# A change to a kernel

A Trainium2 kernel in raw Bass. Each change is traced through the code before it is run; then its result is given, and at the end why.

## The inputs

The reference program's inputs, by name, type and shape:

~~~text
L0_attn_x: float32 [16, 512, 256]
L0_attn_norm_w: float32 [256]
L0_attn_norm_b: float32 [256]
L0_attn_in_proj_w: float32 [1288, 256]
L0_attn_conv_w: float32 [768, 4]
L0_attn_conv_b: float32 [768]
L0_attn_dt_bias: float32 [8]
L0_attn_A_log: float32 [8]
L0_attn_D: float32 [8]
L0_attn_rms_w: float32 [512]
L0_attn_out_proj_w: float32 [256, 512]
L0_ffn_tile_sigs: float32 [8, 256]
L0_ffn_W: float32 [8, 256, 256]
L0_ffn_b: float32 [8, 256]
~~~

## The kernel

This version passes the check below. Parts that the changes do not touch are left out, as marked.

~~~python
import concourse.bass as bass
from concourse import mybir
from contextlib import ExitStack
import numpy as np
P = 128
SEQS, SEQ, DM = 16, 512, 256
TOK = SEQS * SEQ
NCH = TOK // P
CPS = SEQ // P
KT = DM // P
H, HD, NST = 8, 64, 128
DI = H * HD
ZT = DI // P
XT = (DI + 2 * NST) // P
DPROJ = 2 * DI + 2 * NST + H
TAPS = 4
E = 8
FT = NCH + E
FG = 8
EPS = 1e-5
WS = 64.0
PARTS = 3
def program(nc, x, norm_w, norm_b, in_proj_w, conv_w, conv_b, dt_bias, A_log, D, rms_w, out_proj_w,
            tile_sigs, ffn_W, ffn_b, out):
    fp32, fp16, bf16, i32 = mybir.dt.float32, mybir.dt.float16, mybir.dt.bfloat16, mybir.dt.int32
    ACT, ALU, AX = mybir.ActivationFunctionType, mybir.AluOpType, mybir.AxisListType
    xT_d = nc.dram_tensor("xT_scratch", (SEQS, P, 2 * KT * SEQ), fp16).ap()
    cs_d = nc.dram_tensor("cs_scratch", (PARTS * H, TOK), bf16).ap()
    sorted_d = nc.dram_tensor("sorted_scratch", (FT * P, DM), fp32).ap()
    gate_d = nc.dram_tensor("gate_scratch", (FT * P, DM), fp32).ap()
    x_g = x.rearrange("b (c p) d -> b p c d", p=P)
    out_g = out.rearrange("b (c p) d -> b p c d", p=P)
    ctx = ExitStack()
    with ctx:
        def sem(name):
            return ctx.enter_context(nc.semaphore(name))
        def sbuf(stack, name, shape, dt=fp32):
            return stack.enter_context(nc.sbuf_tensor(name, shape, dt))
        bankL = ctx.enter_context(nc.psum_tensor("bankL", [P, 2 * 512], fp32))
        bank = [ctx.enter_context(nc.psum_tensor(f"bank{i}", [P, 512], fp32)) for i in range(6)]
        ident = sbuf(ctx, "ident", [P, P])
        ident_b = sbuf(ctx, "ident_b", [P, P], bf16)
        wz = sbuf(ctx, "w_in", [P, 2, KT, DPROJ], fp16)
        wo = sbuf(ctx, "w_out", [P, ZT, DM])
# ... lines 45 to 53 left out
        dt_all = sbuf(ctx, "dt_all", [P, NCH, H])
# ... lines 55 to 120 left out
        high_stack.close()
        low_stack.close()
        xT = sbuf(ctx, "xT", [P, 2, 2, KT, SEQ], fp16)
        vraw = sbuf(ctx, "vraw", [P, XT, TAPS - 1 + SEQ])
        xc = sbuf(ctx, "xc", [P, 2, XT, SEQ])
        sz = sbuf(ctx, "sz", [P, 2, CPS, DI])
        Em = sbuf(ctx, "Em", [P, 2, H, P])
        xsT = sbuf(ctx, "xsT", [P, 2, DI])
        Xdt = sbuf(ctx, "Xdt", [P, 2, DI])
        Xw = sbuf(ctx, "Xw", [P, 2, DI])
        xD = sbuf(ctx, "xD", [P, 2, DI])
        BT = sbuf(ctx, "BT", [P, NST])
        S = sbuf(ctx, "S", [P, DI])
        Sd = sbuf(ctx, "Sd", [P, DI])
        yo = sbuf(ctx, "yo", [P, DI])
        y = sbuf(ctx, "y", [P, 2, DI])
        ysq = sbuf(ctx, "ysq", [P, DI])
        ssq = sbuf(ctx, "ssq", [P, CPS])
        ms = sbuf(ctx, "ms", [P, CPS])
        rstd = sbuf(ctx, "rstd", [P, CPS])
        yT = sbuf(ctx, "yT", [P, ZT, P])
        xin = sbuf(ctx, "xin", [P, 2, CPS, DM])
        gin = sbuf(ctx, "gin", [P, 2, CPS, DM])
        gidx = sbuf(ctx, "gidx", [P, 2, CPS], i32)
        xn = sbuf(ctx, "xn", [P, CPS, DM])
        fo = sbuf(ctx, "fo", [P, 2, DM])
        ob = sbuf(ctx, "ob", [P, CPS, DM])
        csl = sbuf(ctx, "csl", [32, 2, SEQ], bf16)
        csr = sbuf(ctx, "csr", [32, 2, H, CPS, P], bf16)
        w_loaded, small_loaded, fw_loaded = sem("w_loaded"), sem("small_loaded"), [sem("fw_loaded0"), sem("fw_loaded1")]
        fb_loaded, fw_split, fstep, fw_ready, st_ready = (sem(n) for n in ("fb_loaded", "fw_split", "ffn_weight_step", "fw_ready", "st_ready"))
        te_ready, vraw_ready = sem("te_ready"), sem("vraw_ready")
        const_ready, pstep = sem("const_ready"), sem("pool_setup_step")
        wtr_done, wtr_evac = sem("wtr_done"), sem("wtr_evac")
        wlink, bias_mm, nb_ready = sem("setup_vector_step"), sem("bias_mm"), sem("nb_ready")
# ... lines 156 to 164 left out
        csp_ready, csT_done, csT_evac, cs_stored = (sem(n) for n in ("csp_ready", "csT_done", "csT_evac", "cs_stored"))
        oh_ready, rank_mm, pos_ready = (sem(n) for n in ("oh_ready", "rank_mm", "pos_ready"))
        sx_loaded = [sem(f"sx_loaded{r}") for r in range(4)]
        scattered = [sem(f"scattered{r}") for r in range(4)]
        ft_loaded = [sem(f"ft_loaded{r}") for r in range(FG)]
        fT_done, fhi, flo, fmm, fsilu = (sem(n) for n in ("fT_done", "ffn_hi", "ffn_lo", "ffn_mm", "ffn_silu"))
        g_stored = [sem(f"g_stored{r}") for r in range(4)]
        main_const = sem("main_const")
        xT_loaded = [sem(f"xT_loaded{b}") for b in range(2)]
        cs_loaded = [sem(f"cs_loaded{b}") for b in range(2)]
        xin_loaded = [sem(f"xin_loaded{b}") for b in range(2)]
# ... lines 176 to 178 left out
        xsT_done, xsT_evac, L_done, exp_done, B_done, B_evac, G_done = (sem(n) for n in (
            "xsT_done", "xsT_evac", "L_done", "exp_done", "B_done", "B_evac", "G_done"))
        yoff_done, yd_done, snew_done, yT_done, yT_evac, o_done = (sem(n) for n in (
            "yoff_done", "yd_done", "snew_done", "yT_done", "yT_evac", "o_done"))
        X_ready, M_ready, yo_ready, y_raw, S_ready, fin_step = (sem(n) for n in (
            "X_ready", "M_ready", "yo_ready", "y_raw", "S_ready", "fin_step"))
        Xw_ready, xD_ready, Sd_ready, yD_ready, gated, sq_done, ms_ready, rstd_ready, gidx_ready, xn_done = (sem(n) for n in (
            "Xw_ready", "xD_ready", "Sd_ready", "yD_ready", "gated", "sq_done", "ms_ready", "rstd_ready", "gidx_ready", "xn_done"))
        out_stored = sem("out_stored")
        NW = 11
        wcols = [(i * P, min(P, DPROJ - i * P)) for i in range(NW)]
        N_SMALL = 16 * 11
# ... lines 191 to 194 left out
        def _(sp):
# ... lines 196 to 216 left out
            def first_pass(q, more):
                for r in range(4):
                    j = 4 * q + r
                    sp.wait_ge(xn_ready, j + 1)
                    if more:
                        sp.dma_start(xg[:, r, :, :], x_g[j + 4]).then_inc(x_loaded[r], 16)
                    sp.wait_ge(lo_ready, j + 1)
                    sp.dma_start(xT_d[j], xTs[:, r % 2, :, :, :].rearrange("p a k t -> p (a k t)")).then_inc(xT_stored[r % 2], 16)
# ... lines 225 to 227 left out
            def rows(g, r, q):
                if q is not None:
                    sp.wait_ge(scattered[r], 16 * CPS * q)
                sp.dma_start(sx[:, r, :, :].rearrange("p c d -> p (c d)"),
                             xn_all[:, bass.ts(g, CPS), :].rearrange("p c d -> p (c d)")).then_inc(sx_loaded[r], 16)
                sp.dma_start(idx[:, r, :], pos_all[:, bass.ts(g, CPS)]).then_inc(sx_loaded[r], 16)
            sp.wait_ge(pos_ready, 1)
            for g in range(4):
                rows(g, g, None)
            with sp.Fori(1, SEQS // 4) as q:
                for r in range(4):
                    rows(4 * q + r, r, q)
            for r in range(4):
                sp.wait_ge(scattered[r], 16 * SEQS)
            for r in range(FG):
                sp.dma_start(ft[:, r, :], sorted_d[r * P:(r + 1) * P, :]).then_inc(ft_loaded[r], 16)
            def expert_io(q, more):
                for r in range(FG):
                    n = FG * q + r
                    if more:
                        sp.wait_ge(fT_done, n + 1)
                        sp.dma_start(ft[:, r, :], sorted_d.rearrange("(n p) d -> n p d", p=P)[n + FG]).then_inc(ft_loaded[r], 16)
                    sp.wait_ge(fsilu, n + 1)
                    sp.dma_start(gate_d.rearrange("(n p) d -> n p d", p=P)[n], gt[:, r % 4, :]).then_inc(g_stored[r % 4], 16)
            with sp.Fori(0, FT // FG - 1) as q:
                expert_io(q, True)
            expert_io(FT // FG - 1, False)
            for r in range(4):
                sp.wait_ge(g_stored[r], 16 * (FT // 4))
            sp.wait_ge(main_const, 2)
            def load_seq(s, b):
                sp.dma_start(xT[:, b, :, :, :].rearrange("p a k t -> p (a k t)"), xT_d[s]).then_inc(xT_loaded[b], 16)
            def load_rest(s, b):
                sp.dma_start(xin[:, b, :, :], x_g[s]).then_inc(xin_loaded[b], 16)
                src = cs_d.rearrange("r (s t) -> s r t", t=SEQ)[s]
                sp.dma_start(csl[0:PARTS * H, b, :], src).then_inc(cs_loaded[b], 16)
                sp.dma_start(csr[PARTS * H:PARTS * (H + 1), b, :, :, :].rearrange("o h c l -> o h (c l)"),
                             src.rearrange("(o h) t -> o h t", h=H)).then_inc(cs_loaded[b], 16)
            load_rest(0, 0)
            def main_io(s, b, first, last):
                if not last:
                    if not first:
                        sp.wait_ge(fin_step, 12 * s)
                    load_rest(s + 1, 1 - b)
                    sp.wait_ge(inproj_done, 10 * (s + 1))
                    if not isinstance(s, int) or s < SEQS - 2:
                        load_seq(s + 2, b)
                if not first:
                    sp.wait_ge(fin_step, 12 * s)
                    sp.dma_start(out_g[s - 1], ob[:, :, :]).then_inc(out_stored, 16)
            main_io(0, 0, True, False)
            with sp.Fori(0, SEQS // 2 - 2) as p:
# ... lines 280 to 288 left out
        def _(pool):
            steps = [0]
            def link(ins):
                steps[0] += 1
                ins.then_inc(pstep, 1)
                pool.wait_ge(pstep, steps[0])
# ... lines 295 to 329 left out
            def roots(q):
                for r in range(4):
                    pool.wait_ge(var_ready, 4 * q + r + 1)
                    pool.tensor_tensor(rs2[:, r % 2, :, :], var2[:, r % 2, :, :], mhalf[:, :].rearrange("p (c k) -> p c k", k=2), ALU.pow).then_inc(rs_ready, 1)
# ... lines 334 to 339 left out
            def scatter(q):
                for r in range(4):
                    pool.wait_ge(sx_loaded[r], 32 * (q + 1))
                    pool.sem_inc(scatter_go, 1)
                    for c in range(CPS):
                        pool.indirect_dma_start(out=sorted_d, out_offset=bass.IndirectOffsetOnAxis(ap=idx[:, r, c:c + 1], axis=0),
                                                in_=sx[:, r, c, :], in_offset=None).then_inc(scattered[r], 16)
            pool.wait_ge(zero_written, 16 * (FT // 4))
            with pool.Fori(0, SEQS // 4) as q:
                scatter(q)
            for r in range(4):
                pool.wait_ge(g_stored[r], 16 * (FT // 4))
            pool.memset(csl[:, :, :], 1.0).then_inc(main_const, 1)
            def x_products(s, c):
                n = 4 * s + c
                hb = lambda a: a.unsqueeze(2).to_broadcast([P, H, HD])
                xs3 = xsT[:, c % 2, :].rearrange("p (h d) -> p h d", d=HD)
                pool.wait_ge(xsT_evac, n + 1)
                if c < CPS - 1:
                    pool.tensor_tensor(Xw[:, c % 2, :].rearrange("p (h d) -> p h d", d=HD), xs3, hb(w_of(w_all, n)), ALU.mult).then_inc(Xw_ready, 1)
                pool.tensor_tensor(xD[:, c % 2, :].rearrange("p (h d) -> p h d", d=HD), xs3, hb(D_bc[:, :]), ALU.mult).then_inc(xD_ready, 1)
                if c in (1, 2):
                    pool.wait_ge(S_ready, 3 * s + c)
                    pool.tensor_tensor(Sd[:, :].rearrange("p (h d) -> p h d", d=HD), S[:, :].rearrange("p (h d) -> p h d", d=HD),
                                       hb(w_of(tot_all, n)), ALU.mult).then_inc(Sd_ready, 1)
            def root(n, c):
                pool.wait_ge(sq_done, n + 1)
                pool.tensor_tensor(ms[:, c:c + 1], ssq[:, c:c + 1], epsc[:, :], ALU.add).then_inc(ms_ready, 1)
                pool.wait_ge(ms_ready, n + 1)
                pool.tensor_tensor(rstd[:, c:c + 1], ms[:, c:c + 1], mhalf[:, 0:1], ALU.pow).then_inc(rstd_ready, 1)
            def gather(s, b, chunks, fin):
                if chunks[0] == 0:
                    if fin is not None:
                        pool.wait_ge(fin_step, fin)
                    pool.tensor_copy(gidx[:, b, :], pos_all[:, bass.ts(s, CPS)]).then_inc(gidx_ready, 1)
                    pool.wait_ge(gidx_ready, s + 1)
                    pool.sem_inc(gather_go, 1)
                for c in chunks:
                    pool.indirect_dma_start(out=gin[:, b, c, :], out_offset=None, in_=gate_d,
                                            in_offset=bass.IndirectOffsetOnAxis(ap=gidx[:, b, c:c + 1], axis=0)).then_inc(g_loaded[b], 16)
            def main(s, b, first, more):
                for c in range(CPS):
                    n = 4 * s + c
                    if not (first and c == 0):
                        root(n - 1, (c - 1) % CPS)
                    pool.wait_ge(y_raw, n + 1)
                    if c > 0:
                        pool.tensor_tensor(y[:, c % 2, :], y[:, c % 2, :], xD[:, c % 2, :], ALU.add).then_inc(yD_ready, 1)
                        pool.wait_ge(yD_ready, 3 * s + c)
                    if c == 0:
                        pool.wait_ge(sz_ready, s + 1)
                        pool.wait_ge(inproj_evac, 10 * (s + 1))
                    pool.tensor_tensor(y[:, c % 2, :], y[:, c % 2, :], sz[:, b, c, :], ALU.mult).then_inc(gated, 1)
                    if c < CPS - 1:
                        x_products(s, c + 1)
                    elif more:
                        x_products(s + 1, 0)
                    if more and c > 0:
                        gather(s + 1, 1 - b, ((), (0,), (1,), (2, 3))[c], None if first else 12 * s)
            gather(0, 0, (0, 1, 2, 3), None)
            x_products(0, 0)
            main(0, 0, True, True)
            with pool.Fori(0, SEQS // 2 - 1) as p:
                main(2 * p + 1, 1, False, True)
                main(2 * p + 2, 0, False, True)
            main(SEQS - 1, 1, False, False)
            root(NCH - 1, CPS - 1)
        @block.scalar
        def _(act):
# ... lines 409 to 422 left out
            def highs(q):
                for r in range(4):
                    j = 4 * q + r
                    act.wait_ge(T_done, j + 1)
                    act.wait_ge(xT_stored[r % 2], 16 * (2 * q + r // 2 + 1))
                    for k in range(KT):
                        act.activation(xTs[:, r % 2, 0, k, :], bank[2 * (r % 2) + k][:, :], ACT.Copy).then_inc(hi_ready, 1)
                    act.wait_ge(st_ready, j + 1)
                    for c in range(CPS):
                        last = act.activation(row_of(xn_all, 4 * j + c), xg[:, r, c, :], ACT.Identity, bias=st_of(norm_st, 4 * j + c, 1),
                                              scale=st_of(norm_st, 4 * j + c, 0))
                    last.then_inc(xn_ready, 1)
# ... lines 435 to 465 left out
            def silu_x(s, b):
                act.wait_ge(conv_step, 18 * (s + 1))
                act.activation(xc[:, b, :, :], xc[:, b, :, :], ACT.Silu).then_inc(xc_ready, 1)
            def silu_z(s, b):
                act.wait_ge(inproj_evac, 10 * s + XT + 2)
                act.activation(sz[:, b, 0:2, :], sz[:, b, 0:2, :], ACT.Silu).then_inc(sz_ready, 1)
            act.wait_ge(xT_loaded[0], 16)
            for s in range(2):
# ... lines 474 to 476 left out
                silu_x(s, s)
            def split_hi(n, r):
                act.wait_ge(fT_done, n + 1)
                act.activation(fxT[:, r % 4, 0, :, :], f_in(r).rearrange("p (k t) -> p k t", k=KT), ACT.Copy).then_inc(fhi, 1)
            def experts(q, more, first):
                for r in range(FG):
                    n = FG * q + r
                    if more or r < FG - 2:
                        split_hi(n + 2, (r + 2) % FG)
                    act.wait_ge(fmm, n + 1)
                    if not (first and r < 4):
                        act.wait_ge(g_stored[r % 4], 16 * (2 * q + r // 4))
                    act.activation(gt[:, r % 4, :], f_out(r), ACT.Silu, scale=1.0 / WS).then_inc(fsilu, 1)
            split_hi(0, 0)
            split_hi(1, 1)
            experts(0, True, True)
            with act.Fori(1, FT // FG - 1) as q:
                experts(q, True, False)
            experts(FT // FG - 1, False, False)
            act.wait_ge(main_const, 2)
            for r in range(4):
                act.wait_ge(g_stored[r], 16 * (FT // 4))
            def front(n, c):
                act.wait_ge(L_done, n + 1)
                act.activation(Em[:, c % 2, :, :].rearrange("p h l -> p (h l)"), bankL[:, :], ACT.Exp).then_inc(exp_done, 1)
                act.wait_ge(xsT_done, n + 1)
                act.activation(xsT[:, c % 2, :], bank[2][:, :], ACT.Copy).then_inc(xsT_evac, 1)
            def main(s, b, first, more, more2):
                for c in range(CPS):
                    n = 4 * s + c
                    now = units(c, b, first, more, more2)
                    if c < CPS - 1 or more:
                        front(n + 1, (c + 1) % CPS)
                    if c == 2 and now:
                        silu_z(s + 1, 1 - b)
                    for ds, bb, u in now:
                        evac(s + ds, bb, u, False)
                    if c == 0:
                        if not first:
                            act.wait_ge(fin_step, 12 * s)
                        act.wait_ge(xin_loaded[b], 8 * (s - b) + 16)
                    act.activation(xn[:, c, :], xin[:, b, c, :], ACT.Identity, bias=st_of(norm_st, n, 1), scale=st_of(norm_st, n, 0)).then_inc(xn_done, 1)
                    act.wait_ge(gated, n + 1)
                    act.activation(ysq[:, :], y[:, c % 2, :], ACT.Square, scale=float(DI ** -0.5), accum_out=ssq[:, c:c + 1]).then_inc(sq_done, 1)
                    act.wait_ge(yT_done, n + 1)
                    act.activation(yT[:, :, :].rearrange("p k t -> p (k t)"), bank[2][:, :], ACT.Copy).then_inc(yT_evac, 1)
                    if c == 2 and now:
                        silu_x(s + 1, 1 - b)
            front(0, 0)
            main(0, 0, True, True, True)
            with act.Fori(0, SEQS // 2 - 2) as p:
                main(2 * p + 1, 1, False, True, True)
                main(2 * p + 2, 0, False, True, True)
            main(SEQS - 3, 1, False, True, True)
            main(SEQS - 2, 0, False, True, False)
            main(SEQS - 1, 1, False, False, False)
        @block.vector
        def _(dve):
            steps = [0]
            def wl(ins):
                steps[0] += 1
                ins.then_inc(wlink, 1)
                dve.wait_ge(wlink, steps[0])
            fs = [0]
            def fl(ins):
                fs[0] += 1
                ins.then_inc(fstep, 1)
                dve.wait_ge(fstep, fs[0])
# ... lines 545 to 576 left out
            def moments(r, q):
                dve.wait_ge(x_loaded[r], 16 * (q + 1))
                for c in range(CPS):
                    last = nc.vector.bn_stats(bst[:, r % 2, c, :], xg[:, r, c, :])
                last.then_inc(stats, 1)
            def low(j, r):
                dve.wait_ge(hi_ready, 2 * (j + 1))
                for k in range(KT):
                    last = nc.vector.tensor_tensor(xTs[:, r % 2, 1, k, :], bank[2 * (r % 2) + k][:, :], xTs[:, r % 2, 0, k, :], ALU.subtract)
                last.then_inc(lo_ready, 1)
            def scores(j, r):
                dve.wait_ge(sc_done, j + 1)
                nc.vector.tensor_copy(sd_all[:, bass.ts(j, CPS), :], bankL[:, (r % 2) * 512:(r % 2) * 512 + CPS * 2 * H].rearrange(
                    "p (c k) -> p c k", k=2 * H)).then_inc(sd_ready, 1)
# ... lines 591 to 624 left out
            def link(ins):
                vs[0] += 1
                ins.then_inc(vstep, 1)
                dve.wait_ge(vstep, vs[0])
# ... lines 629 to 701 left out
            def conv(s, b, g, part):
                for tap, i in ((1, 0), (1, 1), (2, 0), (2, 1), (3, 0), (3, 1))[3 * part:3 * part + 3]:
                    m = 2 * g + i
                    if tap == 1:
                        dve.wait_ge(tap0, 6 * s + m + 1)
                    else:
                        dve.wait_ge(conv_step, 18 * s + 6 * g + 2 * (tap - 2) + i + 1)
                    nc.vector.scalar_tensor_tensor(xc[:, b, m, :], vraw[:, m, TAPS - 1 - tap:TAPS - 1 - tap + SEQ],
                                                   cw[:, m, TAPS - 1 - tap:TAPS - tap], xc[:, b, m, :], ALU.mult, ALU.add).then_inc(conv_step, 1)
            dve.wait_ge(cs_stored, 16)
            dve.wait_ge(zero_written, 16 * (FT // 4))
            nc.vector.memset(vraw[:, :, 0:TAPS - 1], 0.0).then_inc(vraw_ready, 1)
            dve.wait_ge(vraw_ready, 1)
            for s in range(2):
                for g in range(3):
                    for part in range(2):
                        conv(s, s, g, part)
            def lows(q):
                for r in range(FG):
                    n = FG * q + r
                    dve.wait_ge(fhi, n + 1)
                    nc.vector.tensor_tensor(fxT[:, r % 4, 1, :, :], f_in(r).rearrange("p (k t) -> p k t", k=KT),
                                            fxT[:, r % 4, 0, :, :], ALU.subtract).then_inc(flo, 1)
            with dve.Fori(0, FT // FG) as q:
                lows(q)
            for r in range(4):
                dve.wait_ge(g_stored[r], 16 * (FT // 4))
            for b in range(2):
                last = nc.vector.tensor_copy(csr[0:PARTS * H, b, :, :, :], blk[:, :, :].unsqueeze(2).to_broadcast([PARTS * H, H, CPS, P]))
            last.then_inc(main_const, 1)
            def finish(s, b, c):
                n = 4 * s + c
                i = c % 2
                dve.wait_ge(o_done, n + 1)
                dve.wait_ge(rstd_ready, n + 1)
                dve.wait_ge(xn_done, n + 1)
                if c == 0:
                    dve.wait_ge(g_loaded[b], 32 * (s - b) + 64)
                    dve.wait_ge(xin_loaded[b], 8 * (s - b) + 16)
                    if not (isinstance(s, int) and s == 0):
                        dve.wait_ge(out_stored, 16 * s)
                nc.vector.scalar_tensor_tensor(fo[:, i, :], bank[5][:, 0:DM], rstd[:, c:c + 1], xn[:, c, :], ALU.mult, ALU.add).then_inc(fin_step, 1)
                dve.wait_ge(fin_step, 3 * n + 1)
                nc.vector.tensor_tensor(fo[:, i, :], fo[:, i, :], gin[:, b, c, :], ALU.mult).then_inc(fin_step, 1)
                dve.wait_ge(fin_step, 3 * n + 2)
                nc.vector.tensor_tensor(ob[:, c, :], fo[:, i, :], xin[:, b, c, :], ALU.add).then_inc(fin_step, 1)
            h3 = lambda a: a.rearrange("p (h d) -> p h d", d=HD)
            hb = lambda a: a.unsqueeze(2).to_broadcast([P, H, HD])
            def front(n, c):
                dve.wait_ge(exp_done, n + 1)
                dve.wait_ge(B_done, n + 1)
                nc.vector.scalar_tensor_tensor(Em[:, c % 2, :, :], Em[:, c % 2, :, :], 1.0, bank[3][:, 0:P].unsqueeze(1).to_broadcast([P, H, P]),
                                               ALU.min, ALU.mult).then_inc(M_ready, 1)
                nc.vector.tensor_copy(BT[:, :], bank[3][:, P:2 * P]).then_inc(B_evac, 1)
                dve.wait_ge(xsT_evac, n + 1)
                nc.vector.tensor_tensor(h3(Xdt[:, c % 2, :]), h3(xsT[:, c % 2, :]), hb(w_of(dt_all, n)), ALU.mult).then_inc(X_ready, 1)
            def main(s, b, first, more):
                for c in range(CPS):
                    n = 4 * s + c
                    if c > 0:
                        dve.wait_ge(yoff_done, 3 * s + c)
                        nc.vector.tensor_tensor(h3(yo[:, :]), h3(bank[5][:, :]), hb(w_of(ea_all, n)), ALU.mult).then_inc(yo_ready, 1)
                        dve.wait_ge(yd_done, n + 1)
                        dve.wait_ge(yo_ready, 3 * s + c)
                        nc.vector.tensor_tensor(y[:, c % 2, :], bank[4][:, :], yo[:, :], ALU.add).then_inc(y_raw, 1)
                    else:
                        dve.wait_ge(yd_done, n + 1)
                        dve.wait_ge(xD_ready, n + 1)
                        nc.vector.tensor_tensor(y[:, c % 2, :], bank[4][:, :], xD[:, c % 2, :], ALU.add).then_inc(y_raw, 1)
                    if c < CPS - 1:
                        dve.wait_ge(snew_done, 3 * s + c + 1)
                        if c == 0:
                            nc.vector.tensor_copy(S[:, :], bank[5][:, :]).then_inc(S_ready, 1)
                        else:
                            dve.wait_ge(Sd_ready, 2 * s + c)
                            nc.vector.tensor_tensor(S[:, :], bank[5][:, :], Sd[:, :], ALU.add).then_inc(S_ready, 1)
                    nxt = c < CPS - 1 or more
                    conv_now = more and c < 3 and not first
                    late = c == CPS - 1
                    if late and not first_chunk(first, c):
                        finish(s, b, c - 1)
                    if nxt:
                        front(n + 1, (c + 1) % CPS)
                    if conv_now:
                        conv(s + 1, 1 - b, c, 0)
                        if c == 2:
                            conv(s + 1, 1 - b, c, 1)
                    if not late and not first_chunk(first, c):
                        if c == 0:
                            finish(s - 1, 1 - b, CPS - 1)
                        else:
                            finish(s, b, c - 1)
                    if conv_now and c < 2:
                        conv(s + 1, 1 - b, c, 1)
            front(0, 0)
            main(0, 0, True, True)
            with dve.Fori(0, SEQS // 2 - 1) as p:
                main(2 * p + 1, 1, False, True)
                main(2 * p + 2, 0, False, True)
            main(SEQS - 1, 1, False, False)
            finish(SEQS - 1, 1, CPS - 1)
        @block.tensor
        def _(pe):
# ... lines 805 to 835 left out
            def scores(j, r):
                pe.wait_ge(lo_ready, j + 1)
                for c in range(CPS):
                    o = (r % 2) * 512 + c * 2 * H
                    terms = [(xTs[:, r % 2, a, k, c * P:(c + 1) * P], w[:, k, :]) for k in range(KT) for a, w in ((0, mhi), (1, mhi), (0, mlo))]
                    for i, (lhs, rhs) in enumerate(terms):
                        last = mm(bankL[:, o:o + 2 * H], lhs, rhs, start=(i == 0), stop=(i == len(terms) - 1))
                last.then_inc(sc_done, 1)
            def first_pass(q, first):
                for r in range(4):
                    j = 4 * q + r
                    if not (first and r == 0):
                        scores(j - 1, (r - 1) % 4)
                    pe.wait_ge(x1_ready, j + 1)
                    for c in range(CPS):
                        for k in range(KT):
                            last = tr(bank[2 * (r % 2) + k][:, c * P:(c + 1) * P], x1g[:, r % 2, c, k * P:(k + 1) * P], ident[:, :])
                    last.then_inc(T_done, 1)
# ... lines 854 to 896 left out
            def transposes(n, r, q):
                pe.wait_ge(ft_loaded[r], 16 * (q + 1))
                for k in range(KT):
                    last = tr(f_in(r)[:, k * P:(k + 1) * P], ft[:, r, k * P:(k + 1) * P], ident[:, :])
                last.then_inc(fT_done, 1)
            def experts(q, more, first):
                word = nc.tensor.value_load(te[0:1, bass.ds(q, 1)], min_val=0, max_val=E ** FG - 1)
                for r in range(FG):
                    n = FG * q + r
                    if r < FG - 2:
                        transposes(n + 2, r + 2, q)
                    elif more:
                        transposes(n + 2, r + 2 - FG, q + 1)
                    e = (word >> (3 * r)) & (E - 1)
                    pe.wait_ge(flo, n + 1)
                    if not (first and r < 4):
                        pe.wait_ge(fsilu, n - 3)
                    o = f_out(r)
                    mm(o, pick[:, :], fb[:, bass.ds(e, 1), :].rearrange("p e d -> p (e d)"), start=True, stop=False)
                    terms = [(k, a, w) for k in range(KT) for a, w in ((0, 0), (1, 0), (0, 1))]
                    for i, (k, a, w) in enumerate(terms):
                        last = mm(o, fxT[:, r % 4, a, k, :], fw[:, w, k, bass.ds(e, 1), :].rearrange("p e d -> p (e d)"),
                                  start=False, stop=(i == len(terms) - 1))
                    last.then_inc(fmm, 1)
            transposes(0, 0, 0)
            transposes(1, 1, 0)
            experts(0, True, True)
            with pe.Fori(1, FT // FG - 1) as q:
                experts(q, True, False)
            experts(FT // FG - 1, False, False)
            pe.wait_ge(main_const, 2)
            def yT_in(n, c):
                pe.wait_ge(gated, n + 1)
                for k in range(ZT):
                    last = tr(bank[2][:, k * P:(k + 1) * P], y[:, c % 2, k * P:(k + 1) * P], ident[:, :])
                last.then_inc(yT_done, 1)
            def out_proj(n):
                pe.wait_ge(yT_evac, n + 1)
                for k in range(ZT):
                    last = mm(bank[5][:, 0:DM], yT[:, k, :], wo[:, k, :], start=(k == 0), stop=(k == ZT - 1))
                last.then_inc(o_done, 1)
            def x_by_token(n, b, c, s, head):
                if c == 0:
                    pe.wait_ge(xc_ready, s + 1)
                if not head:
                    pe.wait_ge(xsT_evac, n)
                    if not (isinstance(n, int) and n < 2):
                        pe.wait_ge(yT_evac, n - 1)
                for k in range(ZT):
                    last = tr(bank[2][:, k * P:(k + 1) * P], xc[:, b, k, c * P:(c + 1) * P], ident[:, :])
                last.then_inc(xsT_done, 1)
            def decay(n, b, c, s, head):
                if not head:
                    pe.wait_ge(exp_done, n)
                if c == 0:
                    pe.wait_ge(cs_loaded[b], 16 * (s - b) + 32)
                for half in range(2):
                    hs = slice(half * 4, half * 4 + 4)
                    o = bankL[:, half * 512:(half + 1) * 512]
                    mm(o, csl[0:PARTS * H + PARTS, b, c * P:(c + 1) * P], csr[0:PARTS * H + PARTS, b, hs, c, :], start=True, stop=False)
                    last = mm(o, ident_b[:, :], maskneg[:, :].unsqueeze(1).to_broadcast([P, 4, P]), start=False, stop=True)
                last.then_inc(L_done, 1)
            def CB(n, b, c, head):
                tok = slice(c * P, (c + 1) * P)
                if not head:
                    pe.wait_ge(B_evac, n)
                mm(bank[3][:, 0:P], xc[:, b, ZT, tok], xc[:, b, ZT + 1, tok], start=True, stop=True)
                tr(bank[3][:, P:2 * P], xc[:, b, ZT, tok], ident[:, :]).then_inc(B_done, 1)
            def main(s, b, first, more, more2):
                for c in range(CPS):
                    n = 4 * s + c
                    tok = slice(c * P, (c + 1) * P)
                    def c_state():
                        if not (first and c < 2):
                            pe.wait_ge(fin_step, 3 * (n - 2) + 1)
                        pe.wait_ge(S_ready, 3 * s + c)
                        mm(bank[5][:, :], xc[:, b, ZT + 1, tok], S[:, :], start=True, stop=True).then_inc(yoff_done, 1)
                    if c in (1, 2):
                        c_state()
                    pe.wait_ge(X_ready, n + 1)
                    pe.wait_ge(M_ready, n + 1)
                    for h in range(H):
                        last = mm(bank[4][:, h * HD:(h + 1) * HD], Em[:, c % 2, h, :], Xdt[:, c % 2, h * HD:(h + 1) * HD], start=True, stop=True)
                    last.then_inc(yd_done, 1)
                    if c == 3:
                        c_state()
                    if c < CPS - 1:
                        decay(n + 1, b, c + 1, s, False)
                        x_by_token(n + 1, b, c + 1, s, False)
                        pe.wait_ge(Xw_ready, 3 * s + c + 1)
                        pe.wait_ge(B_evac, n + 1)
                        if c > 0:
                            pe.wait_ge(yo_ready, 3 * s + c)
                        elif not first:
                            pe.wait_ge(fin_step, 3 * (n - 2) + 1)
                        mm(bank[5][:, :], BT[:, :], Xw[:, c % 2, :], start=True, stop=True).then_inc(snew_done, 1)
                        CB(n + 1, b, c + 1, False)
                    elif more:
                        decay(n + 1, 1 - b, 0, s + 1, False)
                    now = units(c, b, first, more, more2)
                    if c < CPS - 1:
                        for ds, bb, u in now[:1]:
                            in_proj(s + ds, bb, u, False)
                        now = now[1:]
                    if not first_chunk(first, c):
                        if c < CPS - 1:
                            pe.wait_ge(S_ready, 3 * s + c + 1)
                        else:
                            pe.wait_ge(yo_ready, 3 * s + c)
                        out_proj(n - 1)
                    if c == CPS - 1 and more:
                        x_by_token(n + 1, 1 - b, 0, s + 1, False)
                        CB(n + 1, 1 - b, 0, False)
                    for ds, bb, u in now:
                        in_proj(s + ds, bb, u, False)
                    if c < CPS - 1 or more:
                        pe.wait_ge(xsT_evac, n + 2)
                    yT_in(n, c)
            decay(0, 0, 0, 0, True)
            x_by_token(0, 0, 0, 0, True)
            CB(0, 0, 0, True)
            main(0, 0, True, True, True)
            with pe.Fori(0, SEQS // 2 - 2) as p:
                main(2 * p + 1, 1, False, True, True)
                main(2 * p + 2, 0, False, True, True)
            main(SEQS - 3, 1, False, True, True)
            main(SEQS - 2, 0, False, True, False)
# ... lines 1024 to 1026 left out
def units(c, b, first, more, more2):
    if c == CPS - 1:
        return [(2, b, u) for u in (0, 1)] if more2 else []
    return [(1, 1 - b, u) for u in ((2, 3, 4), (5, 6, 7), (8, 9))[c]] if more and not first else []
def first_chunk(first, c):
    return first and c == 0
def w_of(a, n):
    return a[:, bass.ds(n, 1), :].rearrange("p o h -> p (o h)") if not isinstance(n, int) else a[:, n, :]
def st_of(a, n, k):
    return a[:, bass.ds(n, 1), k:k + 1].rearrange("p o k -> p (o k)") if not isinstance(n, int) else a[:, n, k:k + 1]
def row_of(a, n):
    return a[:, bass.ds(n, 1), :].rearrange("p o d -> p (o d)") if not isinstance(n, int) else a[:, n, :]
_INS = ["L0_attn_x", "L0_attn_norm_w", "L0_attn_norm_b", "L0_attn_in_proj_w", "L0_attn_conv_w", "L0_attn_conv_b", "L0_attn_dt_bias",
        "L0_attn_A_log", "L0_attn_D", "L0_attn_rms_w", "L0_attn_out_proj_w", "L0_ffn_tile_sigs", "L0_ffn_W", "L0_ffn_b"]
def kernel(**inputs):
# ... lines 1042 to 1045 left out
    for name in _INS:
        a = np.ascontiguousarray(inputs[name])
        arrays[f"in_{name}"] = a
        args.append(nc.dram_tensor(f"in_{name}", a.shape, mybir.dt.from_np(a.dtype), kind="ExternalInput").ap())
    out = nc.dram_tensor("out_0", (SEQS, SEQ, DM), mybir.dt.float32, kind="ExternalOutput").ap()
# ... lines 1051 to 1054 left out
~~~

## The check

Each version is built for the chip and then run in the instruction-level simulator with its race detector on. The run must end, and the outputs must be finite and agree with the reference within bounds. A version can fail by a data race, a semaphore race, a deadlock, NaN or inf, wrong values, a read of memory that it has not written, or a refusal by the build. The simulator fills memory that was never written with NaN and refuses most reads of bytes that still belong to an earlier tile. The race detector takes semaphore waits and drains, with what follows from them, as order. Queue order serves between TensorE's matmuls and transposes, except in the row-tile case below; on another engine it does not order a compute instruction's write after an earlier compute instruction's read, whatever the distance. It also counts as data races, when nothing orders them, two engines on one PSUM bank and 32-partition quadrant, reads included; two matmuls from different row tiles of one tiling mode into one bank and quadrant; and two Pool instructions in which different Q7 cores both read or both write the same 16 partitions, the cores being counted from each operand's start partition. A wait on an engine's compute instruction covers its earlier compute instructions. Most reads of SBUF or PSUM bytes last written under another tensor's name are refused, padding included.

## Change 1, to the kernel above

~~~diff
--- before.py
+++ after.py
@@ -17,6 +17,7 @@
 E = 8
 FT = NCH + E
 FG = 8
+WEIGHTS_REST, ROWS_REST = 2384, 1024
 EPS = 1e-5
 WS = 64.0
 PARTS = 3
@@ -124,29 +125,31 @@
         vraw = sbuf(ctx, "vraw", [P, XT, TAPS - 1 + SEQ])
         xc = sbuf(ctx, "xc", [P, 2, XT, SEQ])
         sz = sbuf(ctx, "sz", [P, 2, CPS, DI])
+        y = sbuf(ctx, "y", [P, 2, DI])
+        yo = sbuf(ctx, "yo", [P, DI])
+        S = sbuf(ctx, "S", [P, DI])
+        Sd = sbuf(ctx, "Sd", [P, DI])
+        yT = sbuf(ctx, "yT", [P, ZT, P])
+        ysq = sbuf(ctx, "ysq", [P, DI])
+        xn = sbuf(ctx, "xn", [P, CPS, DM])
+        ssq = sbuf(ctx, "ssq", [P, CPS])
+        ms = sbuf(ctx, "ms", [P, CPS])
+        rstd = sbuf(ctx, "rstd", [P, CPS])
+        gidx = sbuf(ctx, "gidx", [P, 2, CPS], i32)
+        sbuf(ctx, "expert_weights_rest", [P, WEIGHTS_REST])
+        fo = sbuf(ctx, "fo", [P, 2, DM])
+        gin = sbuf(ctx, "gin", [P, 2, CPS, DM])
+        ob = sbuf(ctx, "ob", [P, CPS, DM])
+        sbuf(ctx, "expert_rows_rest", [P, ROWS_REST])
+        xin = sbuf(ctx, "xin", [P, 2, CPS, DM])
+        csl = sbuf(ctx, "csl", [32, 2, SEQ], bf16)
+        csr = sbuf(ctx, "csr", [32, 2, H, CPS, P], bf16)
         Em = sbuf(ctx, "Em", [P, 2, H, P])
         xsT = sbuf(ctx, "xsT", [P, 2, DI])
         Xdt = sbuf(ctx, "Xdt", [P, 2, DI])
         Xw = sbuf(ctx, "Xw", [P, 2, DI])
         xD = sbuf(ctx, "xD", [P, 2, DI])
         BT = sbuf(ctx, "BT", [P, NST])
-        S = sbuf(ctx, "S", [P, DI])
-        Sd = sbuf(ctx, "Sd", [P, DI])
-        yo = sbuf(ctx, "yo", [P, DI])
-        y = sbuf(ctx, "y", [P, 2, DI])
-        ysq = sbuf(ctx, "ysq", [P, DI])
-        ssq = sbuf(ctx, "ssq", [P, CPS])
-        ms = sbuf(ctx, "ms", [P, CPS])
-        rstd = sbuf(ctx, "rstd", [P, CPS])
-        yT = sbuf(ctx, "yT", [P, ZT, P])
-        xin = sbuf(ctx, "xin", [P, 2, CPS, DM])
-        gin = sbuf(ctx, "gin", [P, 2, CPS, DM])
-        gidx = sbuf(ctx, "gidx", [P, 2, CPS], i32)
-        xn = sbuf(ctx, "xn", [P, CPS, DM])
-        fo = sbuf(ctx, "fo", [P, 2, DM])
-        ob = sbuf(ctx, "ob", [P, CPS, DM])
-        csl = sbuf(ctx, "csl", [32, 2, SEQ], bf16)
-        csr = sbuf(ctx, "csr", [32, 2, H, CPS, P], bf16)
         w_loaded, small_loaded, fw_loaded = sem("w_loaded"), sem("small_loaded"), [sem("fw_loaded0"), sem("fw_loaded1")]
         fb_loaded, fw_split, fstep, fw_ready, st_ready = (sem(n) for n in ("fb_loaded", "fw_split", "ffn_weight_step", "fw_ready", "st_ready"))
         te_ready, vraw_ready = sem("te_ready"), sem("vraw_ready")
@@ -237,6 +240,12 @@
             with sp.Fori(1, SEQS // 4) as q:
                 for r in range(4):
                     rows(4 * q + r, r, q)
+            def load_rest(s, b):
+                sp.dma_start(xin[:, b, :, :], x_g[s]).then_inc(xin_loaded[b], 16)
+                src = cs_d.rearrange("r (s t) -> s r t", t=SEQ)[s]
+                sp.dma_start(csl[0:PARTS * H, b, :], src).then_inc(cs_loaded[b], 16)
+                sp.dma_start(csr[PARTS * H:PARTS * (H + 1), b, :, :, :].rearrange("o h c l -> o h (c l)"),
+                             src.rearrange("(o h) t -> o h t", h=H)).then_inc(cs_loaded[b], 16)
             for r in range(4):
                 sp.wait_ge(scattered[r], 16 * SEQS)
             for r in range(FG):
@@ -249,21 +258,15 @@
                         sp.dma_start(ft[:, r, :], sorted_d.rearrange("(n p) d -> n p d", p=P)[n + FG]).then_inc(ft_loaded[r], 16)
                     sp.wait_ge(fsilu, n + 1)
                     sp.dma_start(gate_d.rearrange("(n p) d -> n p d", p=P)[n], gt[:, r % 4, :]).then_inc(g_stored[r % 4], 16)
-            with sp.Fori(0, FT // FG - 1) as q:
+            expert_io(0, True)
+            sp.wait_ge(cs_stored, 16)
+            sp.wait_ge(main_const, 2)
+            load_rest(0, 0)
+            with sp.Fori(1, FT // FG - 1) as q:
                 expert_io(q, True)
             expert_io(FT // FG - 1, False)
-            for r in range(4):
-                sp.wait_ge(g_stored[r], 16 * (FT // 4))
-            sp.wait_ge(main_const, 2)
             def load_seq(s, b):
                 sp.dma_start(xT[:, b, :, :, :].rearrange("p a k t -> p (a k t)"), xT_d[s]).then_inc(xT_loaded[b], 16)
-            def load_rest(s, b):
-                sp.dma_start(xin[:, b, :, :], x_g[s]).then_inc(xin_loaded[b], 16)
-                src = cs_d.rearrange("r (s t) -> s r t", t=SEQ)[s]
-                sp.dma_start(csl[0:PARTS * H, b, :], src).then_inc(cs_loaded[b], 16)
-                sp.dma_start(csr[PARTS * H:PARTS * (H + 1), b, :, :, :].rearrange("o h c l -> o h (c l)"),
-                             src.rearrange("(o h) t -> o h t", h=H)).then_inc(cs_loaded[b], 16)
-            load_rest(0, 0)
             def main_io(s, b, first, last):
                 if not last:
                     if not first:
@@ -348,7 +351,7 @@
             with pool.Fori(0, SEQS // 4) as q:
                 scatter(q)
             for r in range(4):
-                pool.wait_ge(g_stored[r], 16 * (FT // 4))
+                pool.wait_ge(scattered[r], 16 * SEQS)
             pool.memset(csl[:, :, :], 1.0).then_inc(main_const, 1)
             def x_products(s, c):
                 n = 4 * s + c
@@ -396,8 +399,10 @@
                         x_products(s + 1, 0)
                     if more and c > 0:
                         gather(s + 1, 1 - b, ((), (0,), (1,), (2, 3))[c], None if first else 12 * s)
+            x_products(0, 0)
+            for r in range(4):
+                pool.wait_ge(g_stored[r], 16 * (FT // 4))
             gather(0, 0, (0, 1, 2, 3), None)
-            x_products(0, 0)
             main(0, 0, True, True)
             with pool.Fori(0, SEQS // 2 - 1) as p:
                 main(2 * p + 1, 1, False, True)
@@ -487,20 +492,18 @@
                     if not (first and r < 4):
                         act.wait_ge(g_stored[r % 4], 16 * (2 * q + r // 4))
                     act.activation(gt[:, r % 4, :], f_out(r), ACT.Silu, scale=1.0 / WS).then_inc(fsilu, 1)
-            split_hi(0, 0)
-            split_hi(1, 1)
-            experts(0, True, True)
-            with act.Fori(1, FT // FG - 1) as q:
-                experts(q, True, False)
-            experts(FT // FG - 1, False, False)
-            act.wait_ge(main_const, 2)
-            for r in range(4):
-                act.wait_ge(g_stored[r], 16 * (FT // 4))
             def front(n, c):
                 act.wait_ge(L_done, n + 1)
                 act.activation(Em[:, c % 2, :, :].rearrange("p h l -> p (h l)"), bankL[:, :], ACT.Exp).then_inc(exp_done, 1)
                 act.wait_ge(xsT_done, n + 1)
                 act.activation(xsT[:, c % 2, :], bank[2][:, :], ACT.Copy).then_inc(xsT_evac, 1)
+            split_hi(0, 0)
+            split_hi(1, 1)
+            experts(0, True, True)
+            front(0, 0)
+            with act.Fori(1, FT // FG - 1) as q:
+                experts(q, True, False)
+            experts(FT // FG - 1, False, False)
             def main(s, b, first, more, more2):
                 for c in range(CPS):
                     n = 4 * s + c
@@ -522,7 +525,6 @@
                     act.activation(yT[:, :, :].rearrange("p k t -> p (k t)"), bank[2][:, :], ACT.Copy).then_inc(yT_evac, 1)
                     if c == 2 and now:
                         silu_x(s + 1, 1 - b)
-            front(0, 0)
             main(0, 0, True, True, True)
             with act.Fori(0, SEQS // 2 - 2) as p:
                 main(2 * p + 1, 1, False, True, True)
@@ -722,13 +724,25 @@
                     dve.wait_ge(fhi, n + 1)
                     nc.vector.tensor_tensor(fxT[:, r % 4, 1, :, :], f_in(r).rearrange("p (k t) -> p k t", k=KT),
                                             fxT[:, r % 4, 0, :, :], ALU.subtract).then_inc(flo, 1)
-            with dve.Fori(0, FT // FG) as q:
-                lows(q)
+            h3 = lambda a: a.rearrange("p (h d) -> p h d", d=HD)
+            hb = lambda a: a.unsqueeze(2).to_broadcast([P, H, HD])
+            def front(n, c):
+                dve.wait_ge(exp_done, n + 1)
+                dve.wait_ge(B_done, n + 1)
+                nc.vector.scalar_tensor_tensor(Em[:, c % 2, :, :], Em[:, c % 2, :, :], 1.0, bank[3][:, 0:P].unsqueeze(1).to_broadcast([P, H, P]),
+                                               ALU.min, ALU.mult).then_inc(M_ready, 1)
+                nc.vector.tensor_copy(BT[:, :], bank[3][:, P:2 * P]).then_inc(B_evac, 1)
+                dve.wait_ge(xsT_evac, n + 1)
+                nc.vector.tensor_tensor(h3(Xdt[:, c % 2, :]), h3(xsT[:, c % 2, :]), hb(w_of(dt_all, n)), ALU.mult).then_inc(X_ready, 1)
+            lows(0)
             for r in range(4):
-                dve.wait_ge(g_stored[r], 16 * (FT // 4))
+                dve.wait_ge(scattered[r], 16 * SEQS)
             for b in range(2):
                 last = nc.vector.tensor_copy(csr[0:PARTS * H, b, :, :, :], blk[:, :, :].unsqueeze(2).to_broadcast([PARTS * H, H, CPS, P]))
             last.then_inc(main_const, 1)
+            front(0, 0)
+            with dve.Fori(1, FT // FG) as q:
+                lows(q)
             def finish(s, b, c):
                 n = 4 * s + c
                 i = c % 2
@@ -745,16 +759,6 @@
                 nc.vector.tensor_tensor(fo[:, i, :], fo[:, i, :], gin[:, b, c, :], ALU.mult).then_inc(fin_step, 1)
                 dve.wait_ge(fin_step, 3 * n + 2)
                 nc.vector.tensor_tensor(ob[:, c, :], fo[:, i, :], xin[:, b, c, :], ALU.add).then_inc(fin_step, 1)
-            h3 = lambda a: a.rearrange("p (h d) -> p h d", d=HD)
-            hb = lambda a: a.unsqueeze(2).to_broadcast([P, H, HD])
-            def front(n, c):
-                dve.wait_ge(exp_done, n + 1)
-                dve.wait_ge(B_done, n + 1)
-                nc.vector.scalar_tensor_tensor(Em[:, c % 2, :, :], Em[:, c % 2, :, :], 1.0, bank[3][:, 0:P].unsqueeze(1).to_broadcast([P, H, P]),
-                                               ALU.min, ALU.mult).then_inc(M_ready, 1)
-                nc.vector.tensor_copy(BT[:, :], bank[3][:, P:2 * P]).then_inc(B_evac, 1)
-                dve.wait_ge(xsT_evac, n + 1)
-                nc.vector.tensor_tensor(h3(Xdt[:, c % 2, :]), h3(xsT[:, c % 2, :]), hb(w_of(dt_all, n)), ALU.mult).then_inc(X_ready, 1)
             def main(s, b, first, more):
                 for c in range(CPS):
                     n = 4 * s + c
@@ -793,7 +797,6 @@
                             finish(s, b, c - 1)
                     if conv_now and c < 2:
                         conv(s + 1, 1 - b, c, 1)
-            front(0, 0)
             main(0, 0, True, True)
             with dve.Fori(0, SEQS // 2 - 1) as p:
                 main(2 * p + 1, 1, False, True)
@@ -918,23 +921,6 @@
                         last = mm(o, fxT[:, r % 4, a, k, :], fw[:, w, k, bass.ds(e, 1), :].rearrange("p e d -> p (e d)"),
                                   start=False, stop=(i == len(terms) - 1))
                     last.then_inc(fmm, 1)
-            transposes(0, 0, 0)
-            transposes(1, 1, 0)
-            experts(0, True, True)
-            with pe.Fori(1, FT // FG - 1) as q:
-                experts(q, True, False)
-            experts(FT // FG - 1, False, False)
-            pe.wait_ge(main_const, 2)
-            def yT_in(n, c):
-                pe.wait_ge(gated, n + 1)
-                for k in range(ZT):
-                    last = tr(bank[2][:, k * P:(k + 1) * P], y[:, c % 2, k * P:(k + 1) * P], ident[:, :])
-                last.then_inc(yT_done, 1)
-            def out_proj(n):
-                pe.wait_ge(yT_evac, n + 1)
-                for k in range(ZT):
-                    last = mm(bank[5][:, 0:DM], yT[:, k, :], wo[:, k, :], start=(k == 0), stop=(k == ZT - 1))
-                last.then_inc(o_done, 1)
             def x_by_token(n, b, c, s, head):
                 if c == 0:
                     pe.wait_ge(xc_ready, s + 1)
@@ -962,6 +948,30 @@
                     pe.wait_ge(B_evac, n)
                 mm(bank[3][:, 0:P], xc[:, b, ZT, tok], xc[:, b, ZT + 1, tok], start=True, stop=True)
                 tr(bank[3][:, P:2 * P], xc[:, b, ZT, tok], ident[:, :]).then_inc(B_done, 1)
+            transposes(0, 0, 0)
+            transposes(1, 1, 0)
+            experts(0, True, True)
+            pe.wait_ge(fsilu, FG)
+            decay(0, 0, 0, 0, True)
+            x_by_token(0, 0, 0, 0, True)
+            CB(0, 0, 0, True)
+            pe.wait_ge(exp_done, 1)
+            pe.wait_ge(xsT_evac, 1)
+            pe.wait_ge(B_evac, 1)
+            with pe.Fori(1, FT // FG - 1) as q:
+                experts(q, True, False)
+            experts(FT // FG - 1, False, False)
+            pe.wait_ge(fsilu, FT)
+            def yT_in(n, c):
+                pe.wait_ge(gated, n + 1)
+                for k in range(ZT):
+                    last = tr(bank[2][:, k * P:(k + 1) * P], y[:, c % 2, k * P:(k + 1) * P], ident[:, :])
+                last.then_inc(yT_done, 1)
+            def out_proj(n):
+                pe.wait_ge(yT_evac, n + 1)
+                for k in range(ZT):
+                    last = mm(bank[5][:, 0:DM], yT[:, k, :], wo[:, k, :], start=(k == 0), stop=(k == ZT - 1))
+                last.then_inc(o_done, 1)
             def main(s, b, first, more, more2):
                 for c in range(CPS):
                     n = 4 * s + c
@@ -1012,9 +1022,6 @@
                     if c < CPS - 1 or more:
                         pe.wait_ge(xsT_evac, n + 2)
                     yT_in(n, c)
-            decay(0, 0, 0, 0, True)
-            x_by_token(0, 0, 0, 0, True)
-            CB(0, 0, 0, True)
             main(0, 0, True, True, True)
             with pe.Fori(0, SEQS // 2 - 2) as p:
                 main(2 * p + 1, 1, False, True, True)
~~~

### Trace

1. The diff in order.
 - Constants `WEIGHTS_REST, ROWS_REST = 2384, 1024` are added.
 - SBUF: `y` to `gidx` move up behind `sz`, followed by a 9536-byte filler; then `fo`, `gin`, `ob`, a 4096-byte filler; then `xin`, `csl`, `csr`, `Em`, `xsT`, `Xdt`, `Xw`, `xD`, `BT`.
 - SP: `load_rest(0, 0)` moves to after `expert_io(0, True)`, behind `cs_stored` and `main_const`; its four `g_stored` waits go.
 - Pool: the `csl` memset waits `scattered` instead of `g_stored`; `x_products(0, 0)` precedes the `g_stored` waits and the gather.
 - Activation: `front(0, 0)` follows `experts(0)`; the `main_const` and `g_stored` waits go.
 - Vector: `lows(0)`, the `csr` copies (behind `scattered`) and `front(0, 0)`, then `lows` 1 to 8.
 - TensorE: `fsilu >= 8`, then decay, x_by_token and CB for chunk 0 (bankL, bank 2, bank 3), three waits, the remaining experts, `fsilu >= 72`.

2. Counts. FT = 64 + 8 = 72 and FT // FG = 9. Every split loop runs group 0, then 1 to 7, then 8; Vector runs 0, then 1 to 8. `scattered[r]` gets 4 trips of 4 DMAs of 16, which is 256 = 16 * SEQS. `g_stored[r]` gets 18 stores of 16, which is 288 = 16 * (FT // 4). `main_const` gets one increment from Pool and one from Vector, and SP waits for 2. Each constant is the full total, so no subset of increments can meet it.

3. Can the new middle section deadlock? TensorE in group 0 makes transposes for tiles 8 and 9 at r = 6 and 7, needing `ft_loaded[0]` and `[1]` at 32; SP issues those loads at r = 0 and 1 of `expert_io(0, True)`, behind `fT_done` 1 and 2. Activation does `split_hi(8, 0)` and `split_hi(9, 1)` and reaches `fsilu` 8. Vector's `lows(0)` needs only `fhi` 1 to 8. SP leaves group 0 at `fsilu` 8 and waits `main_const` 2, which needs `scattered` (long full) and `lows(0)`. Then `cs_loaded[0]` reaches 32.

4. Continuing: `decay` waits `cs_loaded[b], 16 * (s - b) + 32`, which is 32. `L_done` 1 frees Activation's exp, `xsT_done` its copy; Vector has `exp_done` and `B_done`, and raises `B_evac`. TensorE's three waits are met, and nothing there depends on group 1. In group 1 Activation waits `g_stored[0]` at 32, the stores of tiles 0 and 4, both already issued. The cycle closes without a hang.

5. Which PSUM contents live across the insertion? Tiles 8 and 9 are transposed already, but Vector subtracts from `f_in(0)` and `f_in(1)` only in `lows(1)`. Would bankL, bank 2 or bank 3 hold them? The definitions of `f_in` and `f_out` are left out. Their periods can be bounded: tile n + 2 is transposed after `flo >= n`, so `f_in` needs at least three slots; `fsilu, n - 3` gives `f_out` four. An assignment of `bank[r % 4]` to `f_in`, with the rest for `f_out`, would put tiles 8 and 9 in banks 0 and 1, leaving 2 and 3 idle. No printed line shows a clash.

6. Are the other users done with those banks? `pe.wait_ge(fsilu, FG)` covers all eight output reads; `flo >= 8` was waited on in group 0 and covers input reads of tiles 0 to 7, because the subtraction follows `fhi`. In the other direction `exp_done` covers bankL, `xsT_evac` bank 2, and `B_evac` covers Vector's copy and its earlier mask product on bank 3. Before main, `fsilu >= 72` covers outputs and `flo >= 72` inputs. Writing bank 4 or 5 in main is ordered.

7. The early buffers must not lie on live expert buffers. By tensor sizes, the layout puts `xin` onward about 28048 + 18432 bytes past the end of `sz`: 4096 + 5 * 2048 + 4096 + 80 + 9536, then 2048 + 8192 + 4096 + 4096. The visible shapes of `ft`, `fxT` and `gt` come to about 16 KiB if `fxT` is two-byte, and `fw` to 16 KiB on the same basis. The fillers are sized for holes whose definitions are left out; nothing printed contradicts them. Growth is 13632 bytes; the new group sums to 159704, and the limit cannot be compared without the hidden allocations.

8. Who last touched bytes under the early writes? For `xin`, SP has waited on every scatter, so `sx` and `xn_all` are read out. `Em` and `xsT` on Activation follow `L_done`, itself after `cs_loaded`, after SP's `main_const` and `cs_stored`. `Xw` and `xD` follow `xsT_evac`; `BT` and `Xdt` follow `exp_done`. Those chains also carry Vector's and Pool's older work through `main_const`.

9. The weaker ones are the `csl` memset and the `csr` copies. Vector has waited on `cs_stored`, `zero_written` and `scattered`. Pool has `zero_written` and `scattered`, but no printed `cs_stored` or weight-staging wait; formerly `g_stored` implied those through `flo`. If `csl` now covered the staging for `cs_d`, the store could race. The address of that staging is left out, and so is whether it precedes `pos_ready`. This stays open, without a printed line making it a fault.

10. Are the operands of `decay` written under their own names? `csl[0:27]`: rows 0 to 23 by DMA and 24 to 26 by the memset, ordered by SP's `main_const` wait. `csr[0:27]`: 0 to 23 by Vector, 24 to 26 by DMA. TensorE's dropped `main_const` wait is implied by `cs_loaded`. The Trainium skill states that the full 16 per DMA means all its data landed; two DMAs and a wait for 32 satisfy that. `xc_ready` 1 comes from `silu_x(0, 0)` ahead of the experts.

11. The removed waits in main. Activation writes `xn` after its own `fmm >= 72`, so all weight reads have finished. Vector's `y` follows `yd_done` 1, a TensorE increment after all expert matmuls. `fo` and `ob` are written in `finish`, which at chunk 0 waits `g_loaded[0]` 64; those gathers follow Pool's `g_stored` 288, so `gt`, `ft` and `fxT` are idle. `gin` and `gidx` are also behind that wait. SP's `load_rest(1, 1)` touches only halves 1 of buffers already free; `load_seq(2, 0)` waits `inproj_done` 10 and uses `xT`, whose place is unchanged.

12. Do chunk 0's results survive until main? `Em[:, 0]`, `Xdt`, `Xw`, `xD` and `BT` lie past the fillers. The next writers are fronts inside main, whose counts continue at n = 1 (`exp_done` 1 for `decay(1)`, `xsT_evac` 1 for `x_by_token(1)`). Pool reads `xsT[:, 0]` before the gather, in the same counter order.

13. Weighing: every semaphore chain in print closes. The riskiest new access is TensorE's write to bankL and banks 2 and 3 among the experts, closed by `pe.wait_ge(fsilu, FG)` before and the `exp_done`, `xsT_evac` and `B_evac` waits after. What remains is hidden placement, chiefly a race of the `csl` memset. The forecast is a pass.

Verdict before the run: it passes the check (chance of passing: 75 in 100).

### Result

The version passed the check.

## Why change 1 passed

A near version failed with a data race:

~~~text
PsumBankConflict: PSUM bank conflict (core 0): PE WRITE(bankL) and the earlier Activation READ(bankL) both use PSUM bank 0, partitions 0-31, and nothing orders them: the earlier instruction is Activation instruction #312 and engine PE is only synchronized with Activation instructions through #310.
Prior Instruction I-1776 : ACT Activation wait:S[g_stored2]>=272 out=[dt.float32@ffn_gate_set+512:[[1024, 128], [1, 256]]] in=[dt.float32@bankL_set:[[1024, 128], [1, 256]], 0, 0.015625, 0] func=ActivationFunctionType.Silu  update:S[ffn_silu]++1
[cut]
~~~

From that version to this one:

~~~diff
--- before.py
+++ after.py
@@ -962,4 +962,5 @@
                 experts(q, True, False)
             experts(FT // FG - 1, False, False)
+            pe.wait_ge(fsilu, FT)
             def yT_in(n, c):
                 pe.wait_ge(gated, n + 1)
~~~

The near version breaks where TensorE leaves the experts. The change removes `pe.wait_ge(main_const, 2)` before the main part. In the passing kernel that wait covered every expert read: Pool raised `main_const` only after `g_stored` reached 288 on all four semaphores, and SP issues each store behind `fsilu`. Now `main_const` is raised during group 0.

Without `pe.wait_ge(fsilu, FT)`, TensorE's latest ties to Activation are `fsilu` 68 (`n - 3` with n = 71) and `flo` 72, which follows `split_hi(71)`. Activation issues that split before the Silu reads of tiles 69, 70 and 71. In the main part `decay(1, ...)` waits only `exp_done` 1, met long before.

The near version lacks exactly this wait. Its message names a Silu read of `bankL` waiting on `g_stored2` at 272 = 16 * (2 * 8 + 1), so q = 8 and r = 6: tile 70. It says PE is synchronized only through #310; the read is #312. The PE write is likely the one in `decay(1, ...)`.

The rule, stated in the message and in the Trainium skill's PSUM page, is that two engines on one bank and quadrant need an order. `fsilu` at 72 supplies it.

On a chip. No chip run of this version is shown, and a pass in the simulator leaves that open.

The trace in hindsight. Step 6 decided it: "Before main, `fsilu >= 72` covers outputs and `flo >= 72` inputs". Step 13 instead ranked the earlier write behind `pe.wait_ge(fsilu, FG)` as riskiest; no run tests the removal of that line.

One step is false. Step 12 says "The next writers are fronts inside main"; that fails for `Xw` and `xD`, which Pool's `x_products` writes next, half 0 in `x_products(0, 2)`.

Steps 5, 7 and 9 rested on left-out definitions. The message shows that `f_out(6)` lies in `bankL`, which step 5 left open. The pass settles, for the checker, the placement behind the fillers and the doubt over the `csl` memset.

To carry over. When a late wait such as `main_const` is satisfied earlier, list what it implied for each engine that drops it. Check that the last PSUM reads, here tiles 69 to 71, are still ordered before the next TensorE writes to their banks.
